# A change to a kernel

A Trainium2 kernel in raw Bass. Each change is traced through the code before it is run; then its result is given, and at the end why.

## The inputs

From the reference program:

~~~python
kernel_name = 'mk_vit_tower_postln_d2_tok_img1024_r4_68bce4'
~~~

The reference program's inputs, by name, type and shape:

~~~text
x: float32 [16, 3, 96, 96]
L0_tok_W: float32 [768, 256]
L0_tok_b: float32 [256]
L0_attn_Wq: float32 [256, 256]
L0_attn_Wk: float32 [256, 256]
L0_attn_Wv: float32 [256, 256]
L0_attn_Wo: float32 [256, 256]
L0_attn_bo: float32 [256]
L0_attn_rel_emb: float32 [32, 16]
L0_ffn_gate_w: bfloat16 [32, 256]
L0_ffn_bias: float32 [32]
L0_ffn_W1: bfloat16 [32, 256, 128]
L0_ffn_W3: bfloat16 [32, 256, 128]
L0_ffn_W2: bfloat16 [32, 128, 256]
L0_ffn_sw1: bfloat16 [128, 256]
L0_ffn_sw3: bfloat16 [128, 256]
L0_ffn_sw2: bfloat16 [256, 128]
L1_attn_w_qkv: float32 [768, 256]
L1_attn_w_out: float32 [256, 256]
L1_attn_b_out: float32 [256]
L1_ffn_phi_w: float32 [2048, 256]
L1_ffn_phi_b: float32 [2048]
L1_ffn_expert_w: float32 [64, 256, 256]
L1_ffn_expert_b: float32 [64, 256]
~~~

## The kernel

This version passes the check below. Parts that the changes do not touch are left out, as marked.

~~~python
from contextlib import ExitStack
import concourse.bass as bass
from concourse import mybir
ALU = mybir.AluOpType
ACT = mybir.ActivationFunctionType
AX = mybir.AxisListType
F32 = mybir.dt.float32
F16 = mybir.dt.float16
BF16 = mybir.dt.bfloat16
U32 = mybir.dt.uint32
I32 = mybir.dt.int32
P = 128
NIMG, SEQ = 16, 36
TOK = NIMG * SEQ
D = 256
KD = D // P
TILES = -(-TOK // P)
TPAD = TILES * P
LAST = TOK - (TILES - 1) * P
HEADS, DH = 16, 16
HH = HEADS // KD
GROUP = NIMG // 2
GT = GROUP * SEQ
SLOT = 64
PAIRS = NIMG // 2
PATCH_K = 768 // P
NEXP, TOPK, CAP = 32, 4, 256
CHUNKS = [(0, 256), (256, TOK - 256)]
SE, SP = 64, 32
NP_ = SE * SP
NPT = NP_ // P
HALF = NP_ // 2
PAIRS_OF_SLOTS = NPT // 2
EPS = 1e-5
TURNED = ((0, 2 * P), (2 * P, TPAD))
SCALE = DH ** -0.5
MOE_W = 2 * KD * P + D
# ... lines 38 to 45 stand in the diff
W_SCALE = 256.0
SPLIT = ((0, 0), (0, 1), (1, 0))
EW_DMA = 2
BUCKETS = 32
CF = {}
CB = {}
_at = 0
for _n, _w in (("ident", P), ("head", HH), ("cmask", SEQ), ("keep", SEQ), ("ones32", 32), ("iota", NEXP),
               ("cos", SEQ), ("sin", SEQ)):
    CF[_n] = (_at, _w)
    _at += _w
CF_W = _at
_at = 0
for _n, _w in (("before", P), ("ones", P), ("bucket", SEQ + SLOT - 1)):
    CB[_n] = (_at, _w)
    _at += _w
CB_W = _at + _at % 2
class Chain:
    def __init__(self, eng, sem):
        self.eng, self.sem, self.n = eng, sem, 0
    def mark(self, ins):
# ... lines 67 to 71 left out
    def link(self, ins):
        self.need(self.mark(ins))
def build(nc, a, out):
    ctx = ExitStack()
    with ctx:
# ... lines 77 to 88 left out
        attn_b = sb("attn_b", [P, D])
# ... lines 90 to 93 left out
        aw = sb("aw", [P, 6, KD, D])
        phi = sb("phi", [P, KD, NP_])
        h = sb("h", [P, TILES, D])
        hT = sb("hT", [P, KD, TPAD])
        xhi = sb("xhi", [P, KD, TPAD], F16)
        xlo = sb("xlo", [P, KD, TPAD], F16)
# ... lines 100 to 102 left out
        ew = sb("ew", [P, EW_SLOTS, KD, D])
        moe_slots = -(-(NEXP + 1) * MOE_W // (2 * KD * D))
        ew_first = EW_SLOTS - moe_slots
        moe_w = ew[:, ew_first:, :, :].rearrange("p a b c -> p (a b c)").bitcast(BF16)[:, 0:(NEXP + 1) * MOE_W]
        moe_w = moe_w.rearrange("p (e w) -> p e w", w=MOE_W)
        R1 = 24800
        r1 = sb("r1", [P, R1])
        def carve(at, *shape):
            n = 1
            for s in shape:
                n *= s
            v = r1[:, at:at + n]
            assert at + n <= R1, (at, shape)
            if len(shape) > 1:
                names = "abcdef"[:len(shape)]
                v = v.rearrange("p (" + " ".join(names) + ") -> p " + " ".join(names),
                                **{x: s for x, s in zip(names[1:], shape[1:])})
            return v
        patches = carve(0, PATCH_K, TOK)
        tokw = carve(PATCH_K * TOK, PATCH_K, D)
        BD = carve(0, 4, GROUP, HH, SEQ)
        at = 4 * GROUP * HH * SEQ
        Vbd = carve(at, NIMG, HEADS // 2, 32); at += NIMG * HEADS // 2 * 32
        xTi = carve(at, KD, NIMG, SLOT); at += KD * NIMG * SLOT
        pads = carve(at, 2, KD, NIMG, SLOT); at += 2 * KD * NIMG * SLOT
        oT = carve(at, KD, TPAD); at += KD * TPAD
        low = at
        pad1 = at - KD * TPAD - KD * NIMG * SLOT
        S0 = carve(pad1, 3, HEADS, SEQ)
        bias0 = carve(at, HEADS, SEQ); at += HEADS * SEQ
        Pb = carve(at, 2, HEADS // 2, 2, SLOT); at += 2 * HEADS * SLOT
        PT = carve(at, 2, HEADS // 2, 2, SEQ); at += 2 * HEADS * SEQ
        sm0 = carve(at, 3, 3, HEADS); at += 9 * HEADS
        at = low
        Qs = carve(at, 2, 4, GT); at += 8 * GT
        E1 = carve(at, 3, 2, 2, 4, SEQ); at += 12 * 4 * SEQ
        dn1 = xhi[:, 0, 0:8 * SEQ].bitcast(F32).rearrange("p (a b) -> p a b", a=2)
        at = 0
        act_s = carve(at, 2, 320); at += 640
        act_p = carve(at, 2, 320); at += 640
        act_m = carve(at, 3, 320); at += 960
        act_r = carve(at, 2, 320); at += 640
        parts = carve(at, PARTS * 3 * 160).bitcast(BF16).rearrange("p (u j n) -> p u j n", u=PARTS, j=3)
        at += PARTS * 3 * 160
        gbc = carve(at, 3, TOK); at += 3 * TOK
        gT = carve(at, TPAD); at += TPAD
        rsc = carve(at, 8, TILES, NEXP); at += 8 * TILES * NEXP
        rmask = carve(at, TILES * NEXP // 2); at += TILES * NEXP // 2
        rmax = carve(at, TILES, 8); at += 8 * TILES
# ... lines 152 to 157 stand in the diff
        Eb = carve(at, 3, HALF)
        Dp = carve(at + 3 * HALF, 3 * HALF).bitcast(F16).rearrange("p (b j n) -> p b j n", b=3, j=2)
        CT = carve(at, 2 * NPT * P).bitcast(F16).rearrange("p (b j n t) -> p b j n t", b=2, j=2, n=NPT)
        at += 2 * NPT * P
        ebr = [None, carve(at, NPT // 2, D)]; at += NPT // 2 * D
        XTt = carve(at, 2, 2, KD, P); at += 4 * KD * P
        Yt = carve(at, NPT, D); at += NPT * D
        Yp = r1[:, at - NPT * D:at].bitcast(F16).rearrange("p (n j d) -> p n j d", n=NPT, j=2)
        ebr[0] = carve(at, NPT // 2, D); at += NPT // 2 * D
# ... lines 167 to 195 stand in the diff
            if name not in S:
                S[name] = sem(name)
            return S[name]
        for n in ("ld_bo1 ld_const ld_attn0 ld_attn1 ld_phi ld_phib ld_gate ld_out "
                  "dve_chain").split():
            s(n)
        ld_moe = [sem(f"ld_moe{i}") for i in range(-(-(NEXP + 1) // MOE_CHUNK))]
        ld_ew = [sem(f"ld_ew{i}") for i in range(EW_SLOTS // EW_DMA)]
        ld_patch = [sem(f"ld_patch{i}") for i in range(PATCH_K)]
        ld_g = [sem(f"ld_g{i}") for i in range(3)]
        ld_eb = [sem(f"ld_eb{i}") for i in range(2)]
        for n in ("hT_mm hT_sb h_tr h_res xTi_ok zero_ok bias_mm bias_ok relp_ok "
                  "q_mm q_sb k_mm kbd_ok kbd_act v_mm v_sb_a v_sb_d sc_mm sc_free mx_ok sub_ok exp_ok rs_ok p_ok "
                  "tr_mm pt_ok av_mm oT_ok wo_mm r_ok var_ok std_ok ln_ok lnT_mm lnT_sb "
                  "route_mm route_sc mask_ok pos_mm g_ok gT_mm gT_sb g_st ab_mm silu_ok p1_ok m_ok hi_ok rest_ok "
                  "mid_ok parts_ok w2_used "
                  "qk_mm qk_act rope_ok x1i q1a_ok q1d_ok q1p_ok v1_mm v1_a v1_d s1_mm e1_ok e1m_ok av1_mm o1_ok "
                  "wo1_mm pC l_mm l_sb mD sD eD rD nD xt_mm xt_sb mC sC eC rC nC xln xtan xtT_mm xtT_sb yh_ok yl_ok ct_lo "
                  "phi_hi phi_lo phib_ok dh_ok dl_ok hh_ok hl_ok spare_ok "
                  "yt_mm yt_sb ct_mm ct_sb y_mm y_sb fin_ok hT_zero xhi_ok").split():
            s(n)
        block = ctx.enter_context(nc.Block())
        def tiles(t):
# ... lines 219 to 224 stand in the diff
        def _(sp):
            for k in range(PATCH_K):
                sp.dma_start(tokw[:, k, :], a["tok_w"][k * P:(k + 1) * P, :]).then_inc(ld_patch[k], 16)
                sp.dma_start(patches[:, k, :], a["patches"][k * P:(k + 1) * P, :]).then_inc(ld_patch[k], 16)
            sp.dma_start(cf[:, :], a["cf"]).then_inc(s("ld_const"), 16)
            sp.dma_start(cb[:, :], a["cb"]).then_inc(s("ld_const"), 16)
            sp.dma_start(tokb[:, :], a["tok_b"]).then_inc(s("ld_const"), 16)
            sp.dma_start(attn_b[:, :], a["bo0"].partition_broadcast(P)).then_inc(s("ld_const"), 16)
            sp.dma_start(route_b[:, :], a["route_b"].partition_broadcast(P)).then_inc(s("ld_const"), 16)
            sp.dma_start(relf[:, 0, :], a["rel_emb"]).then_inc(s("ld_const"), 16)
            for i, n in enumerate(("wq0", "wk0", "wv0", "wo0")):
                sp.dma_start(aw[:, i], a[n].rearrange("(k p) n -> p k n", p=P)).then_inc(s("ld_attn0"), 16)
            sp.dma_start(gate_w[:, :, :], a["gate_w"].rearrange("(k p) n -> p k n", p=P)).then_inc(s("ld_gate"), 16)
            for i, q in enumerate(ld_moe):
                e0 = i * MOE_CHUNK
                e1 = min(e0 + MOE_CHUNK, NEXP + 1)
                sp.dma_start(moe_w[:, e0:e1, :], a["moe_w"][e0:e1].rearrange("e p w -> p e w")).then_inc(q, 16)
            for k in range(KD):
                sp.dma_start(phi[:, k, :], a["phi_w"][k * P:(k + 1) * P, :]).then_inc(s("ld_phi"), 16)
            sp.wait_ge(s("wo_mm"), TILES)
            sp.wait_ge(s("h_res"), 3)
# ... lines 246 to 259 stand in the diff
                    i = e // EW_DMA
                    if i >= len(ld_ew):
                        sp.wait_ge(ld_ew[i % len(ld_ew)], 16)
                    sp.dma_start(expert_at(e, EW_DMA).rearrange("p n k h -> p (n k) h"),
                                 ewd[:, e:e + EW_DMA].rearrange("p n k h -> p (n k) h")).then_inc(ld_ew[i % len(ld_ew)], 16)
            def slot_bias(hf):
                for j in range(4):
# ... lines 267 to 281 stand in the diff
                sp.wait_ge(s("yt_mm"), (e - AGAIN) // 8 + 1)
                load_experts(e, e + EW_DMA)
            outs = 0
            for t in range(TILES):
                sp.wait_ge(s("fin_ok"), t + 1)
                n = tiles(t)
                sp.dma_start(out[t * P:t * P + n, :], h[0:n, t, :]).then_inc(s("ld_out"), 16)
                outs += 16
            sp.wait_ge(s("ld_out"), outs)
        @block.tensor
        def _(pe):
            mm = nc.tensor.matmul
            def proj(b, w, g, dh, src=hT):
                for k in range(KD):
                    m = mm(bank[b][:, 0:GT], aw[:, w, k, dh * P:(dh + 1) * P], src[:, k, g * GT:(g + 1) * GT],
                           start=(k == 0), stop=(k == KD - 1))
                return m
            def values(w, b, signal, first=0):
                for j in range(2):
                    for k in range(KD):
                        m = mm(bank[first + b][:, j * D:(j + 1) * D],
                               xTi[:, k, 4 * b + 2 * j:4 * b + 2 * j + 2, :].rearrange("p i t -> p (i t)"),
                               aw[:, w, k, :], start=(k == 0), stop=(k == KD - 1), skip_group_check=True)
                m.then_inc(s(signal), 1)
            def out_proj(w, signal):
                for t in range(TILES):
                    for k in range(KD):
                        m = mm(rows(0, t), oT[:, k, t * P:(t + 1) * P], aw[:, w, k, :],
# ... lines 310 to 319 left out
            for k in range(PATCH_K):
                pe.wait_ge(ld_patch[k], 32)
                for dh in range(KD):
                    for g in range(2):
                        m = mm(bank[piece(g, dh)][:, 0:GT], tokw[:, k, dh * P:(dh + 1) * P],
                               patches[:, k, g * GT:(g + 1) * GT], start=(k == 0), stop=(k == PATCH_K - 1))
# ... lines 326 to 339 left out
            for t in range(TILES):
# ... lines 341 to 343 left out
                for dh in range(KD):
                    m = nc.tensor.transpose(bank[b][:, (t % 2) * D + dh * P:(t % 2) * D + (dh + 1) * P],
# ... lines 346 to 416 left out
            for t in range(TILES):
                n = 0
                for part in (xhi, xlo):
                    for k in range(KD):
                        m = mm(bank[7][:, t * NEXP:(t + 1) * NEXP], part[:, k, t * P:(t + 1) * P], gate_w[:, k, :],
# ... lines 422 to 437 left out
            def up(u):
# ... lines 439 to 443 left out
                for b in range(2):
                    j = 0
                    for part in (xhi, xlo):
                        for k in range(KD):
                            o = (b * KD + k) * P
                            m = mm(bank[3 + 2 * (u % 2) + b][:, 0:n], moe_w[:, e, o:o + P], part[:, k, t0:t0 + n],
# ... lines 450 to 452 left out
            def down(u):
# ... lines 454 to 458 left out
                for t in range(t0 // P, -(-(t0 + n) // P)):
                    k = tiles(t)
                    for j in range(3):
                        m = mm(rows(0, t)[0:k], parts[:, u % PARTS, j, t * P - t0:t * P - t0 + k],
                               moe_w[:, e, 2 * KD * P:MOE_W], start=(e == 0 and t % 2 == 0 and j == 0),
                               stop=(e == NEXP and j == 2), skip_group_check=True)
                m.then_inc(s("w2_used"), 1)
            for u in range(UNITS + MOE_LAG):
                if u < UNITS:
# ... lines 468 to 483 left out
            def scores1(st):
                u, j = st // 4, st % 4
                g, dh = u // 2, u % 2
                if j == 0:
                    pe.wait_ge(s("rope_ok"), 4 + 2 * dh + g + 1)
# ... lines 489 to 505 left out
                g, dh = u // 2, u % 2
                if st == 0:
                    pe.wait_ge(s("v1_a"), 4)
                    pe.wait_ge(s("v1_d"), 4)
                pe.wait_ge(s("e1m_ok"), st + 1)
                if st >= 2:
                    pe.wait_ge(s("o1_ok"), st - 1)
                for hp in range(4):
                    to = bank[4 + 2 * (st % 2)][32 * hp:32 * hp + 32, :]
                    for im in range(2):
                        mm(to[:, im * SEQ:(im + 1) * SEQ], Vbd[:, g * GROUP + 2 * j + im, dh * 4 + hp, :],
                           E1[:, st % 3, 0, im, hp, :], start=True, stop=True, skip_group_check=True)
                    m = mm(bank[5 + 2 * (st % 2)][32 * hp:32 * hp + 32, 0:2 * SEQ], c["ones32"],
                           E1[:, st % 3, 1, :, hp, :], start=True, stop=True, skip_group_check=True)
                m.then_inc(s("av1_mm"), 1)
            for st in range(18):
                if st < 16:
                    scores1(st)
                if st >= 2:
                    apply1(st - 2)
            pe.wait_ge(s("o1_ok"), 16)
            pe.wait_ge(s("e1_ok"), 16)
# ... lines 528 to 535 stand in the diff
                    n = 2 * u + q
                    if n >= 4:
                        pe.wait_ge(s("l_sb"), n - 3)
                    o = hf * HALF + q * 512
                    mm(bank[n % 4][:, :], cbv["ones"][0:96], phib3[0:96, o:o + 512], start=True, stop=False)
                    for k in range(KD):
                        for i, j in SPLIT:
                            m = mm(bank[n % 4][:, :], (xhi, xlo)[i][:, k, t * P:(t + 1) * P],
                                   phip[:, j, k, o:o + 512], start=False, stop=(k == KD - 1 and i == 1))
                    m.then_inc(s("l_mm"), 1)
            def gather(u):
                hf, t = u // TILES, u % TILES
                pe.wait_ge(s("dl_ok"), u + 1)
                if u == 0:
                    pe.wait_ge(s("hl_ok"), 1)
                if u == TILES:
                    pe.wait_ge(s("xt_sb"), 4)
                k = tiles(t)
                for n in range(8):
                    for i, j in SPLIT:
                        m = mm(bank[4 + n // 2][:, (n % 2) * D:(n % 2 + 1) * D],
# ... lines 557 to 569 left out
            def slots_out(m):
# ... lines 571 to 576 left out
                for i in range(2):
                    for k in range(KD):
                        for j in range(4):
                            x = mm(bank[2 + m % 2][32 * j:32 * j + 32, i * D:(i + 1) * D],
# ... lines 581 to 594 left out
            def combine(t):
# ... lines 596 to 605 left out
                for n in range(NPT):
                    for i, j in SPLIT:
                        m = mm(bank[t % 2][0:k, 0:D], CT[:, t % 2, i, n, 0:k], Yp[:, n, j, :],
# ... lines 609 to 630 left out
        def _(act):
            A = nc.scalar.activation
            def scaled_copies(to, src):
                for hd in range(HH):
                    m = A(to[:, :, hd, :], src, ACT.Copy, scale=c["head"][:, hd:hd + 1])
                return m
            def values_evac(b, im, signal, first=0):
                v = bank[first + b][64 * im:64 * im + 64, :].rearrange("p (j h a d) -> p j h a d", j=2, a=2, d=DH)
                for par in range(2):
                    to = Vbd[64 * par:64 * par + 64, 4 * b:4 * b + 4].rearrange("p (j i) h d -> p j i h d", i=2)
                    m = A(to[:, :, im, :, DH * par:DH * par + DH], v[:, :, :, par, :], ACT.Copy)
                m.then_inc(s(signal), 1)
            roots = [0]
            def std(t0, t1):
                roots[0] += 1
                act.wait_ge(s("var_ok"), roots[0])
                A(ln[:, 1, t0:t1], ln[:, 0, t0:t1], ACT.Sqrt).then_inc(s("std_ok"), 1)
            def high_rows(n):
                for i, (c0, c1) in enumerate(TURNED):
                    act.wait_ge(s("lnT_mm"), 2 * n - 1 + i)
                    for dh in range(KD):
                        A(xhi[:, dh, c0:c1], bank[3 + 2 * i + dh][:, 0:c1 - c0], ACT.Copy).then_inc(s("xhi_ok"), 1)
            def warm(f):
                A(spare[:, 1:2], spare[:, 0:1], f)
            act.wait_ge(s("spare_ok"), 1)
            act.wait_ge(s("ld_const"), 96)
            for i in range(4):
                dh, g = i // 2, i % 2
                act.wait_ge(s("hT_mm"), i + 1)
                A(hT[:, dh, g * GT:(g + 1) * GT], bank[i][:, 0:GT], ACT.Identity,
                  bias=tokb[:, dh:dh + 1]).then_inc(s("hT_sb"), 1)
            for i in range(4):
# ... lines 663 to 666 left out
                A(pads[:, 0, dh, g * GROUP:(g + 1) * GROUP, 0:SEQ],
                  bank[i][:, 0:GT].rearrange("p (i t) -> p i t", i=GROUP), ACT.Copy, scale=SCALE).then_inc(s("q_sb"), 1)
            for g in range(2):
                act.wait_ge(s("k_mm"), 2 * g + 2)
                scaled_copies(BD[:, piece(g, 1)], bank[4 + piece(g, 1)][:, 0:GT].rearrange("p (i t) -> p i t", i=GROUP))\
# ... lines 672 to 675 left out
            def evac_pt(i):
# ... lines 677 to 679 left out
                for b in range(2):
                    m = A(PT[:, i % 2, 4 * b:4 * b + 4],
                          bank[4 + b][:, :].rearrange("p (h i q) -> p h i q", h=4, i=2)[:, :, :, 0:SEQ], ACT.Copy)
                m.then_inc(s("pt_ok"), 1)
            for i in range(PAIRS + 2):
                if i < PAIRS:
                    act.wait_ge(s("sub_ok"), i + 1)
                    A(S0[:, i % 3], S0[:, i % 3], ACT.Exp).then_inc(s("exp_ok"), 1)
# ... lines 688 to 694 left out
            A(rsc[:, 1], bank[7][:, 0:TILES * NEXP].rearrange("p (t e) -> p t e", t=TILES),
# ... lines 696 to 698 left out
            def silu(u):
                act.wait_ge(s("ab_mm"), u + 1)
                if u >= 2:
                    act.wait_ge(s("p1_ok"), u - 1)
                A(act_s[:, u % 2, 0:unit(u)[1]], bank[3 + 2 * (u % 2)][:, 0:unit(u)[1]], ACT.Silu)\
                    .then_inc(s("silu_ok"), 1)
            def high(u):
                act.wait_ge(s("m_ok"), u + 1)
                if u >= PARTS:
                    act.wait_ge(s("w2_used"), u - PARTS + 1)
                n = unit(u)[1]
                A(parts[:, u % PARTS, 0, 0:n], act_m[:, u % 3, 0:n], ACT.Copy).then_inc(s("hi_ok"), 1)
            def middle(u):
                act.wait_ge(s("rest_ok"), u + 1)
                n = unit(u)[1]
                A(parts[:, u % PARTS, 1, 0:n], act_r[:, u % 2, 0:n], ACT.Copy).then_inc(s("mid_ok"), 1)
            for u in range(UNITS + 2):
                if u < UNITS:
                    silu(u)
                if u == 1:
                    act.wait_ge(s("gT_mm"), 1)
                    A(gT[0:NEXP, 0:4 * P], bank[7][0:NEXP, :], ACT.Copy).then_inc(s("gT_sb"), 1)
                    A(gT[0:NEXP, 4 * P:TPAD], bank[0][0:NEXP, 0:P], ACT.Copy).then_inc(s("gT_sb"), 1)
                if 1 <= u <= UNITS:
# ... lines 723 to 728 stand in the diff
            for i, (c0, c1) in enumerate(TURNED):
                act.wait_ge(s("lnT_mm"), 3 + i)
                A(hT[:, 0, c0:c1], bank[3 + 2 * i][:, 0:c1 - c0], ACT.Copy).then_inc(s("lnT_sb"), 1)
            def plain1(u):
                src = Qs[:, 1, u, :].rearrange("p (i t) -> p i t", i=GROUP)
                scaled_copies(BD[:, 2 * u + 1], src).then_inc(s("q1a_ok"), 1)
            for n in range(8):
                g, dh = n % 2, (n // 2) % 2
                act.wait_ge(s("qk_mm"), n + 1)
                src = bank[n][:, 0:GT]
                if n < 4:
                    A(Qs[:, 1, 2 * g + dh, :], src, ACT.Copy).then_inc(s("qk_act"), 1)
                else:
                    if n == 4:
                        act.wait_ge(s("qk_act"), 4)
                        plain1(0)
                        act.wait_ge(s("zero_ok"), 6)
                    A(pads[:, 1, dh, g * GROUP:(g + 1) * GROUP, 0:SEQ], src.rearrange("p (i t) -> p i t", i=GROUP),
                      ACT.Copy).then_inc(s("qk_act"), 1)
            for j in range(4):
                act.wait_ge(s("v1_mm"), j + 1)
# ... lines 750 to 762 stand in the diff
                for kind in range(2):
                    m = A(E1[:, st % 3, kind].rearrange("p a b c -> p (a b c)"),
                          bank[2 * (st % 2) + kind][:, 0:288], ACT.Exp, scale=SCALE)
                m.then_inc(s("e1_ok"), 1)
            std(0, 2)
            std(2, 5)
            warm(ACT.Exp)
            high_rows(3)
            A(hp[:, :, 0, :], h[:, :, :], ACT.Copy).then_inc(s("hh_ok"), 1)
            def exp_c(t):
                act.wait_ge(s("sC"), t + 1)
                A(L[:, t, :], L[:, t, :], ACT.Exp).then_inc(s("eC"), 1)
            def slots_tanh(n):
                if n % 8 == 0:
                    act.wait_ge(s("xln"), n // 8 + 1)
                i = n % 8
                A(Xs[:, n, :], Xs[:, n, :], ACT.Tanh, bias=ln[:, 4, i:i + 1], scale=ln[:, 2, i:i + 1])\
                    .then_inc(s("xtan"), 1)
            def slots_turned(m):
                act.wait_ge(s("xtT_mm"), m + 1)
                if m >= 2:
                    act.wait_ge(s("yt_mm"), m - 1)
                A(XTt[:, m % 2].rearrange("p i a b -> p (i a b)"), bank[m % 2][:, :], ACT.Copy)\
                    .then_inc(s("xtT_sb"), 1)
            def slots_high(q):
                act.wait_ge(s("yt_sb"), 2 * q + 2)
                n = slice(4 * (q % 2), 4 * (q % 2) + 4)
                A(Yp[:, 4 * q:4 * q + 4, 0, :], ebr[q // 2][:, n, :], ACT.Copy).then_inc(s("yh_ok"), 1)
            def weights_turned(t):
                for b in range(4):
# ... lines 793 to 795 left out
                    A(CT[:, t % 2, 0, 4 * b:4 * b + 4].rearrange("p a b -> p (a b)"), bank[4 + b][:, :],
                      ACT.Copy, scale=C_SCALE).then_inc(s("ct_sb"), 1)
            def logits_out(u):
                hf, t = u // TILES, u % TILES
                for q in range(2):
                    o = hf * HALF + q * 512
                    act.wait_ge(s("l_mm"), 2 * u + q + 1)
                    A(L[:, t, o:o + 512], bank[(2 * u + q) % 4][:, :], ACT.Copy, scale=1.0 / W_SCALE)\
                        .then_inc(s("l_sb"), 1)
            def exp_d(u):
                act.wait_ge(s("sD"), u + 1)
                A(Eb[:, u % 3, :], Eb[:, u % 3, :], ACT.Exp).then_inc(s("eD"), 1)
            def high_d(u):
# ... lines 809 to 811 left out
                A(Dp[:, u % 3, 0, :], Eb[:, u % 3, :], ACT.Copy, scale=C_SCALE).then_inc(s("dh_ok"), 1)
# ... lines 813 to 844 left out
        def _(dve):
# ... lines 846 to 848 left out
            def layernorm(signal, counts, groups, k_last):
                for b0, b1 in groups:
                    for b in range(b0, b1):
                        dve.wait_ge(s(signal), counts[b])
                        w, k = (2, P) if b < 2 else (1, k_last)
                        link(V.tensor_tensor(
                            h[0:k, 2 * b:2 * b + w, :], bank[b][0:k, 0:w * D].rearrange("p (t d) -> p t d", t=w),
# ... lines 856 to 861 left out
            def normed(t0, t1, signal):
# ... lines 863 to 870 left out
                for t in range(t0, t1):
                    V.tensor_scalar(h[:, t, :], h[:, t, :], mv[:, t, 0:1], ln[:, 2, t:t + 1], ALU.subtract,
                                    ALU.mult).then_inc(s(signal), 1)
# ... lines 874 to 878 left out
            def low_rows():
                for i, (c0, c1) in enumerate(TURNED):
                    for dh in range(KD):
                        high_count[0] += 1
                        dve.wait_ge(s("xhi_ok"), high_count[0])
                        V.tensor_tensor(xlo[:, dh, c0:c1], bank[3 + 2 * i + dh][:, 0:c1 - c0], xhi[:, dh, c0:c1],
                                        ALU.subtract).then_inc(s("lnT_sb"), 1)
            def newton_step(t0, t1):
                v, y, x = ln[:, 0, t0:t1], ln[:, 2, t0:t1], ln[:, 3, t0:t1]
                link(V.tensor_tensor(x, y, y, ALU.mult))
                link(V.scalar_tensor_tensor(x, x, -0.5, v, ALU.mult, ALU.mult))
                link(V.scalar_tensor_tensor(y, x, 1.5, y, ALU.add, ALU.mult))
            def values_evac(b, im, signal, first=0):
                v = bank[first + b][64 * im:64 * im + 64, :].rearrange("p (j h a d) -> p j h a d", j=2, a=2, d=DH)
# ... lines 893 to 896 left out
            def expand(to, src):
                return V.tensor_tensor(to, src.unsqueeze(2).broadcast_to([P, GROUP, HH, SEQ]),
                                       c["head"].unsqueeze(1).unsqueeze(3).broadcast_to([P, GROUP, HH, SEQ]),
                                       ALU.mult)
# ... lines 901 to 904 left out
            link(V.tensor_tensor(relf[:, 1, :], relf[:, 0, :], relp[0:32, :], ALU.subtract))
            link(V.tensor_copy(relp[32:64, :], relf[:, 1, :]))
            link(V.tensor_copy(sm0[0:32, 0, 0].bitcast(BF16)[:, 0:HEADS], relf[:, 1, :]))
            link(V.tensor_tensor(relf[:, 1, :], relf[:, 1, :], sm0[0:32, 0, 0].bitcast(BF16)[:, 0:HEADS],
                                 ALU.subtract))
# ... lines 910 to 918 left out
            for i in range(3):
                dve.wait_ge(s("h_tr"), i + 1)
                w = 2 if i < 2 else 1
                V.tensor_tensor(h[:, 2 * i:2 * i + w, :],
                                bank[4 + i % 2][:, 0:w * D].rearrange("p (t d) -> p t d", t=w),
                                attn_b[:, :].unsqueeze(1).broadcast_to([P, w, D]), ALU.add).then_inc(s("h_res"), 1)
            dve.wait_ge(s("hT_mm"), 4)
            for g in range(2):
                dve.wait_ge(s("k_mm"), 2 * g + 1)
                expand(BD[:, piece(g, 0)], bank[4 + piece(g, 0)][:, 0:GT].rearrange("p (i t) -> p i t", i=GROUP))\
# ... lines 929 to 976 left out
            link(V.tensor_tensor(rsc[:, 4], rsc[:, 1], rsc[:, 3], ALU.mult))
            link(V.tensor_reduce(rsum[:, 0, :], rsc[:, 4], AX.X, ALU.add))
            link(V.tensor_scalar(rsum[:, 0, :], rsum[:, 0, :], 1e-12, None, ALU.max))
            link(V.reciprocal(rsum[:, 1, :], rsum[:, 0, :]))
            link(V.tensor_tensor(rsc[:, 4], rsc[:, 4], rsum[:, 1, :].unsqueeze(2).broadcast_to([P, TILES, NEXP]),
                                 ALU.mult))
            dve.wait_ge(s("pos_mm"), 1)
            link(V.tensor_scalar(rsc[:, 6], bank[7][:, 0:TILES * NEXP].rearrange("p (t e) -> p t e", t=TILES),
                                 float(CAP), None, ALU.is_lt))
            V.tensor_tensor(rsc[:, 5], rsc[:, 4], rsc[:, 6], ALU.mult).then_inc(s("g_ok"), 1)
            def product(u):
                n = CHUNKS[u % 2][1]
                dve.wait_ge(s("silu_ok"), u + 1)
                if u >= 2:
                    dve.wait_ge(s("m_ok"), u - 1)
                V.tensor_tensor(act_p[:, u % 2, 0:n], bank[4 + 2 * (u % 2)][:, 0:n], act_s[:, u % 2, 0:n],
                                ALU.mult).then_inc(s("p1_ok"), 1)
            def rest(u):
                n = CHUNKS[u % 2][1]
                dve.wait_ge(s("hi_ok"), u + 1)
                V.tensor_tensor(act_r[:, u % 2, 0:n], act_m[:, u % 3, 0:n], parts[:, u % PARTS, 0, 0:n],
                                ALU.subtract).then_inc(s("rest_ok"), 1)
            def low_part(u):
                n = CHUNKS[u % 2][1]
# ... lines 1001 to 1006 stand in the diff
                if u >= 2:
# ... lines 1008 to 1013 stand in the diff
            def by_image(v):
                return v.rearrange("p (i t) -> p i t", i=GROUP)
            for n in range(8):
                g, dh = n % 2, (n // 2) % 2
                dve.wait_ge(s("qk_act"), n + 1)
                if n < 4:
                    src, to = by_image(Qs[:, 1, 2 * g + dh, :]), by_image(Qs[:, 0, 2 * g + dh, :])
                else:
                    src, to = (pads[:, kind, dh, g * GROUP:(g + 1) * GROUP, 0:SEQ] for kind in (1, 0))
                if n == 4:
                    dve.wait_ge(s("zero_ok"), 6)
                swapped, turned_x = by_image(rt[:, n % 2, 0]), by_image(rt[:, n % 2, 1])
                V.tensor_tensor(turned_x, src, c["cos"].unsqueeze(1).broadcast_to([P, GROUP, SEQ]), ALU.mult)
                link(V.stream_shuffle(swapped, src, swap))
                link(V.tensor_tensor(swapped, swapped, c["sin"].unsqueeze(1).broadcast_to([P, GROUP, SEQ]), ALU.mult))
                V.tensor_tensor(to, turned_x, swapped, ALU.add).then_inc(s("rope_ok"), 1)
            dve.wait_ge(s("zero_ok"), 6)
            for j in range(4):
                dve.wait_ge(s("v1_mm"), j + 1)
                values_evac(j, 1, "v1_d", 4)
            def plain1(u):
                dve.wait_ge(s("s1_mm"), 4 * (u - 1))
                expand(BD[:, 2 * (u % 2) + 1], Qs[:, 1, u, :].rearrange("p (i t) -> p i t", i=GROUP))\
                    .then_inc(s("q1d_ok"), 1)
            def out1(st):
                u, j = st // 4, st % 4
                g, dh = u // 2, u % 2
                dve.wait_ge(s("av1_mm"), st + 1)
                link(V.reciprocal(dn1[:, st % 2, :], bank[5 + 2 * (st % 2)][:, 0:2 * SEQ]))
                o = (g * GROUP + 2 * j) * SEQ
                V.tensor_tensor(oT[:, dh, o:o + 2 * SEQ], bank[4 + 2 * (st % 2)][:, 0:2 * SEQ], dn1[:, st % 2, :],
                                ALU.mult).then_inc(s("o1_ok"), 1)
# ... lines 1046 to 1067 stand in the diff
            for t in range(TILES):
                m = V.tensor_tensor(h[:, t, :], h[:, t, :], attn_b[:, :], ALU.add)
            link(m)
            layernorm("wo1_mm", (2, 4, 5), ((0, 1), (1, 3)), P)
            low_rows()
            def max_c(t, hf):
                V.tensor_reduce(smC[:, t, 2 * hf, :],
                                L[:, t, hf * HALF:(hf + 1) * HALF].rearrange("p (n s) -> p s n", s=SP), AX.X,
                                ALU.max).then_inc(s("pC"), 1)
                if hf:
                    dve.wait_ge(s("pC"), TILES + t + 1)
                    V.tensor_tensor(smC[:, t, 0, :], smC[:, t, 0, :], smC[:, t, 2, :], ALU.max).then_inc(s("mC"), 1)
            def sum_c(t):
                dve.wait_ge(s("eC"), t + 1)
                link(V.tensor_reduce(smC[:, t, 1, :], L[:, t, :].rearrange("p (n s) -> p s n", s=SP), AX.X,
                                     ALU.add))
                return ch.mark(V.reciprocal(smC[:, t, 1, :], smC[:, t, 1, :]))
            def norm_c(t, summed):
                ch.need(summed)
                V.tensor_tensor(L[:, t, :].rearrange("p (n s) -> p n s", s=SP),
                                L[:, t, :].rearrange("p (n s) -> p n s", s=SP),
                                smC[:, t, 1, :].unsqueeze(1).broadcast_to([P, SE, SP]),
                                ALU.mult).then_inc(s("nC"), 1)
            def max_d(u):
                hf, t = u // TILES, u % TILES
                dve.wait_ge(s("l_sb"), 2 * u + 2)
                V.tensor_reduce(smD[:, u % 2, 0, :],
                                L[:, t, hf * HALF:(hf + 1) * HALF].rearrange("p (n s) -> p n s", s=SP), AX.X,
# ... lines 1096 to 1103 left out
            def low_d(u):
                dve.wait_ge(s("dh_ok"), u + 1)
                V.scalar_tensor_tensor(Dp[:, u % 3, 1, :], Eb[:, u % 3, :], C_SCALE, Dp[:, u % 3, 0, :], ALU.mult,
                                       ALU.subtract).then_inc(s("dl_ok"), 1)
# ... lines 1108 to 1124 left out
            def slots_norm(hf):
                guess = ln[:, 2, 0:8].bitcast(I32)
                link(V.tensor_scalar(guess, ln[:, 0, 0:8].bitcast(I32), 1, None, ALU.logical_shift_right))
                link(V.tensor_scalar(guess, guess, -1, 0x5F3759DF, ALU.mult, ALU.add))
                for _ in range(3):
                    newton_step(0, 8)
                V.scalar_tensor_tensor(ln[:, 4, 0:8], mv[:, 0:8, 0], -1.0, ln[:, 2, 0:8], ALU.mult, ALU.mult)\
# ... lines 1132 to 1154 left out
            def weights_low(t):
                for b in range(4):
                    dve.wait_ge(s("ct_sb"), 4 * t + b + 1)
                    n = slice(4 * b, 4 * b + 4)
                    V.scalar_tensor_tensor(CT[:, t % 2, 1, n].rearrange("p a b -> p (a b)"), bank[4 + b][:, :],
                                           C_SCALE, CT[:, t % 2, 0, n].rearrange("p a b -> p (a b)"), ALU.mult,
                                           ALU.subtract).then_inc(s("ct_lo"), 1)
# ... lines 1162 to 1180 left out
            for t in range(TILES):
# ... lines 1182 to 1187 left out
                V.scalar_tensor_tensor(h[0:k, t, :], bank[t % 2][0:k, 0:D], 1.0 / C_SCALE, h[0:k, t, :], ALU.mult,
# ... lines 1189 to 1197 left out
        def _(pool):
# ... lines 1199 to 1211 left out
            def norm0(i):
# ... lines 1213 to 1215 left out
                G.tensor_tensor(Pb[:, i % 2].rearrange("p a b c -> p (a b) c")[:, :, 0:SEQ], S0[:, i % 3],
                                bcast(sm0[:, i % 3, 2, :]), ALU.mult).then_inc(s("p_ok"), 1)
            for i in range(PAIRS + 1):
                if i < PAIRS:
                    pool.wait_ge(s("mx_ok"), i + 1)
                    G.tensor_tensor(S0[:, i % 3], S0[:, i % 3], bcast(sm0[:, i % 3, 0, :]), ALU.subtract)\
# ... lines 1222 to 1224 left out
            for u in range(UNITS):
# ... lines 1226 to 1233 left out
                G.tensor_tensor(act_m[:, u % 3, 0:n], act_p[:, u % 2, 0:n], gbc[:, (e - 1) % 3, t0:t0 + n],
                                ALU.mult).then_inc(s("m_ok"), 1)
            pool.wait_ge(s("w2_used"), UNITS)
# ... lines 1237 to 1243 left out
            def rotated1(u):
                if u >= 2:
                    pool.wait_ge(s("s1_mm"), 4 * (u - 1))
                pool.wait_ge(s("rope_ok"), (1, 3, 2, 4)[u])
                src = Qs[:, 0, u, :].rearrange("p (i t) -> p i t", i=GROUP)
                G.tensor_tensor(BD[:, 2 * (u % 2)], src.unsqueeze(2).broadcast_to([P, GROUP, HH, SEQ]),
                                c["head"].unsqueeze(1).unsqueeze(3).broadcast_to([P, GROUP, HH, SEQ]),
                                ALU.mult).then_inc(s("q1p_ok"), 1)
            rotated1(0)
            rotated1(1)
            for st in range(16):
                pool.wait_ge(s("e1_ok"), st + 1)
                v = E1[:, st % 3, 0].rearrange("p a b c -> p (a b) c")
                G.tensor_tensor(v, v, c["keep"].unsqueeze(1).broadcast_to([P, 8, SEQ]), ALU.mult)\
# ... lines 1258 to 1262 left out
            def sub_d(u):
# ... lines 1264 to 1267 left out
                G.tensor_tensor(by_expert(Eb[:, u % 3]), by_expert(L[:, t, hf * HALF:(hf + 1) * HALF]),
                                smD[:, u % 2, 0, :].unsqueeze(2).broadcast_to([P, HALF // SP, SP]),
                                ALU.subtract).then_inc(s("sD"), 1)
            def norm_d(u):
                pool.wait_ge(s("rD"), u + 1)
                G.tensor_tensor(by_expert(Eb[:, u % 3]), by_expert(Eb[:, u % 3]),
                                smD[:, u % 2, 1, :].unsqueeze(2).broadcast_to([P, HALF // SP, SP]),
                                ALU.mult).then_inc(s("nD"), 1)
            def sub_c(t):
                pool.wait_ge(s("mC"), t + 1)
                pool.wait_ge(s("sD"), TILES + t + 1)
                G.tensor_tensor(by_expert(L[:, t, :]), by_expert(L[:, t, :]),
                                smC[:, t, 0, :].unsqueeze(1).broadcast_to([P, SE, SP]),
                                ALU.subtract).then_inc(s("sC"), 1)
            pool.wait_ge(s("hh_ok"), 1)
            G.tensor_tensor(hp[:, :, 1, :], h[:, :, :], hp[:, :, 0, :], ALU.subtract).then_inc(s("hl_ok"), 1)
# ... lines 1284 to 1288 left out
            def slots_low(q):
                pool.wait_ge(s("yh_ok"), q + 1)
                n = slice(4 * (q % 2), 4 * (q % 2) + 4)
                G.tensor_tensor(Yp[:, 4 * q:4 * q + 4, 1, :], ebr[q // 2][:, n, :], Yp[:, 4 * q:4 * q + 4, 0, :],
                                ALU.subtract).then_inc(s("yl_ok"), 1)
# ... lines 1294 to 1299 left out
NAMES = ["patches", "tok_w", "tok_b", "wq0", "wk0", "wv0", "wo0", "bo0", "rel_emb", "gate_w", "route_b", "moe_w",
         "wq1", "wk1", "wv1", "wo1", "bo1", "phi_w", "phi_b", "expert_w", "expert_b", "cf", "cb"]
def constants(np):
# ... lines 1303 to 1328 left out
    for part in range(3):
        for i in range(BUCKETS):
            b("bucket")[part * BUCKETS + i] = (bucket == i)
    return cf, cb
def kernel(**inputs):
# ... lines 1334 to 1345 left out
    q1, k1, v1 = qkv[:, 0:D], qkv[:, D:2 * D], qkv[:, 2 * D:3 * D]
    cf, cb = constants(_np)
    host = {
# ... lines 1349 to 1357 left out
        "wo1": i["L1_attn_w_out"].T, "bo1": i["L1_attn_b_out"],
        "phi_w": i["L1_ffn_phi_w"].T, "phi_b": i["L1_ffn_phi_b"],
        "expert_w": i["L1_ffn_expert_w"],
        "expert_b": i["L1_ffn_expert_b"].reshape(NPT, 4, D).transpose(1, 0, 2).reshape(4, NPT * D),
# ... lines 1362 to 1369 left out
    out = nc.dram_tensor("out_0_dram", (TOK, D), _mybir.dt.float32, kind="ExternalOutput").ap()
    vit_tower(nc, *args, out)
    r = _run(nc, [arrays], core_ids=[0])
    return r.results[0]["out_0_dram"].reshape(NIMG, SEQ, D)
~~~

## The check

Each version is built for the chip and then run in the instruction-level simulator with its race detector on. The run must end, and the outputs must be finite and agree with the reference within bounds. A version can fail by a data race, a semaphore race, a deadlock, NaN or inf, wrong values, a read of memory that it has not written, or a refusal by the build. The simulator fills memory that was never written with NaN and refuses most reads of bytes that still belong to an earlier tile. The race detector takes semaphore waits and drains, with what follows from them, as order. Queue order serves between TensorE's matmuls and transposes, except in the row-tile case below; on another engine it does not order a compute instruction's write after an earlier compute instruction's read, whatever the distance. It also counts as data races, when nothing orders them, two engines on one PSUM bank and 32-partition quadrant, reads included; two matmuls from different row tiles of one tiling mode into one bank and quadrant; and two Pool instructions in which different Q7 cores both read or both write the same 16 partitions, the cores being counted from each operand's start partition. A wait on an engine's compute instruction covers its earlier compute instructions. Most reads of SBUF or PSUM bytes last written under another tensor's name are refused, padding included.

## Change 1, to the kernel above

~~~diff
--- before.py
+++ after.py
@@ -38,8 +38,8 @@
 MOE_CHUNK = 3
 PARTS = 4
 MOE_LAG = 4
-PHI_AT = (3, 6, 9, 12)
-BIAS_AT = 10
+PHI_FIRST = 8
+BIAS_FIRST = PHI_FIRST + 16
 UNITS = 2 * (NEXP + 1)
 EW_SLOTS = 32
 C_SCALE = 1024.0
@@ -152,6 +152,7 @@
         ridx = carve(at, TILES, 8); at += 8 * TILES
         req = carve(at, TILES, NEXP, TOPK); at += TILES * NEXP * TOPK
         rsum = carve(at, 2, TILES); at += 2 * TILES
+        phib = carve(at, NP_); at += NP_
         maskb = rmask.bitcast(BF16).rearrange("p (t e) -> p t e", t=TILES)
         at = 0
         L = carve(at, TILES, NP_); at += TILES * NP_
@@ -167,29 +168,28 @@
         smD = carve(at, 2, 2, HALF // SP); at += 4 * HALF // SP
         smC = carve(at, TILES, 3, SP); at += 3 * TILES * SP
         Xs = Yt
-        AW_SLOTS, PHI_SLOTS, BIAS_SLOTS = 6, NP_ // D, NP_ // (KD * D)
-        LOW = EW_SLOTS - PHI_SLOTS - BIAS_SLOTS - BIAS_SLOTS // 2
-        HALF_BIAS = EW_SLOTS - PHI_SLOTS - BIAS_SLOTS // 2
+        AW_SLOTS, PHI_SLOTS, BIAS_SLOTS = 6, NP_ // D, NP_ // (2 * KD * D)
+        PARTS_AT = 8
+        UPPER_AT = PARTS_AT + PHI_SLOTS + BIAS_SLOTS
         def slot_floats(e0, e1):
             return ew[:, e0:e1].rearrange("p a b c -> p (a b c)")
-        phip = slot_floats(EW_SLOTS - PHI_SLOTS, EW_SLOTS).bitcast(F16).rearrange("p (j k n) -> p j k n", j=2, k=KD)
-        phib = slot_floats(LOW, HALF_BIAS)
-        phib3 = slot_floats(HALF_BIAS, EW_SLOTS - PHI_SLOTS).bitcast(BF16)
-        rt = slot_floats(EW_SLOTS - PHI_SLOTS, EW_SLOTS)[:, 0:4 * GT].rearrange("p (b i n) -> p b i n", b=2, i=2)
+        phip = slot_floats(PARTS_AT, PARTS_AT + PHI_SLOTS).bitcast(F16)\
+            .rearrange("p (j k n) -> p j k n", j=2, k=KD)
+        phib3 = slot_floats(PARTS_AT + PHI_SLOTS, UPPER_AT).bitcast(BF16)
+        rt = slot_floats(EW_SLOTS - 4, EW_SLOTS)[:, 0:4 * GT].rearrange("p (b i n) -> p b i n", b=2, i=2)
         phi_slots = phi[:, :, :].rearrange("p k n -> p (k n)").rearrange("p (s k h) -> p s k h", k=KD, h=D)
         hp = hT[:, :, :].rearrange("p k n -> p (k n)").bitcast(F16).rearrange("p (t j d) -> p t j d", t=TILES, j=2)
-        FIRST = LOW + PHI_SLOTS + AW_SLOTS
-        AGAIN = FIRST + EW_SLOTS - LOW
+        PHI_E = PARTS_AT
+        UPPER_E = PHI_E + PHI_SLOTS
+        AW_E = UPPER_E + EW_SLOTS - UPPER_AT
+        MIDDLE_E = AW_E + AW_SLOTS
+        AGAIN = MIDDLE_E + UPPER_AT - PARTS_AT
         def expert_at(e, n=1):
-            if e < LOW:
-                return ew[:, e:e + n]
-            if e < LOW + PHI_SLOTS:
-                return phi_slots[:, e - LOW:e - LOW + n]
-            if e < FIRST:
-                return aw[:, e - LOW - PHI_SLOTS:e - LOW - PHI_SLOTS + n]
-            if e < AGAIN:
-                return ew[:, e - FIRST + LOW:e - FIRST + LOW + n]
-            return ew[:, e - AGAIN:e - AGAIN + n]
+            e %= AGAIN
+            for first, place, at in ((MIDDLE_E, ew, PARTS_AT), (AW_E, aw, 0), (UPPER_E, ew, UPPER_AT),
+                                     (PHI_E, phi_slots, 0), (0, ew, 0)):
+                if e >= first:
+                    return place[:, at + e - first:at + e - first + n]
         gT_dram = nc.dram_tensor("gT_scratch", [NEXP, TOK], F32, kind="Internal").ap()
         S = {}
         def s(name):
@@ -219,6 +219,8 @@
             return P if t < TILES - 1 else LAST
         def rows(b, t):
             return bank[b + t // 2][:, (t % 2) * D:(t % 2 + 1) * D]
+        def eighth(q):
+            return q // 4, slice(q % 4 * 512, (q % 4 + 1) * 512)
         def piece(g, dh):
             return dh * 2 + g
         @block.sync
@@ -246,14 +248,13 @@
             for i, n in enumerate(("wq1", "wk1", "wv1", "wo1")):
                 sp.dma_start(aw[:, i], a[n].rearrange("(k p) n -> p k n", p=P)).then_inc(s("ld_attn1"), 16)
             sp.wait_ge(s("gT_sb"), 2)
+            sp.dma_start(phib[0:96, :], a["phi_b"].partition_broadcast(96)).then_inc(s("ld_phib"), 16)
             sp.dma_start(gT_dram, gT[0:NEXP, 0:TOK]).then_inc(s("g_st"), 16)
             sp.wait_ge(s("g_st"), 16)
             for e in range(NEXP):
                 if e >= 3:
                     sp.wait_ge(s("m_ok"), 2 * (e - 1))
                 sp.dma_start(gbc[:, e % 3, :], gT_dram[e].partition_broadcast(P)).then_inc(ld_g[e % 3], 16)
-            sp.wait_ge(s("w2_used"), UNITS)
-            sp.dma_start(attn_b[:, :], a["bo1"].partition_broadcast(P)).then_inc(s("ld_bo1"), 16)
             ewd = a["expert_w"].rearrange("n (k p) h -> p n k h", p=P)
             def load_experts(e0, e1):
                 for e in range(e0, e1, EW_DMA):
@@ -267,15 +268,19 @@
                     sp.dma_start(ebr[hf][32 * j:32 * j + 32].rearrange("p n d -> p (n d)"),
                                  a["expert_b"][j, hf * NPT // 2 * D:(hf + 1) * NPT // 2 * D]
                                  .partition_broadcast(32)).then_inc(ld_eb[hf], 16)
-            sp.dma_start(phib[0:96, :], a["phi_b"].partition_broadcast(96)).then_inc(s("ld_phib"), 16)
-            load_experts(0, LOW)
-            sp.wait_ge(s("phi_lo"), 4)
-            load_experts(LOW, LOW + PHI_SLOTS)
+            load_experts(0, PHI_E)
+            sp.wait_ge(s("phi_lo"), 8)
+            load_experts(PHI_E, UPPER_E)
+            sp.wait_ge(s("w2_used"), UNITS)
+            sp.dma_start(attn_b[:, :], a["bo1"].partition_broadcast(P)).then_inc(s("ld_bo1"), 16)
+            load_experts(UPPER_E, AW_E - 4)
+            sp.wait_ge(s("rope_ok"), 8)
+            load_experts(AW_E - 4, AW_E)
             sp.wait_ge(s("wo1_mm"), TILES)
-            load_experts(LOW + PHI_SLOTS, FIRST)
+            load_experts(AW_E, MIDDLE_E)
             slot_bias(0)
             sp.wait_ge(s("l_mm"), 4 * TILES)
-            load_experts(FIRST, AGAIN)
+            load_experts(MIDDLE_E, AGAIN)
             sp.wait_ge(s("xt_mm"), 2 * TILES)
             slot_bias(1)
             for e in range(AGAIN, SE, EW_DMA):
@@ -528,8 +533,8 @@
             out_proj(3, "wo1_mm")
             turn(2 * TILES)
             pe.wait_ge(s("lnT_sb"), 12)
-            pe.wait_ge(s("phi_lo"), 4)
-            pe.wait_ge(s("phib_ok"), 1)
+            pe.wait_ge(s("phi_lo"), 8)
+            pe.wait_ge(s("phib_ok"), 4)
             def logits(u):
                 hf, t = u // TILES, u % TILES
                 for q in range(2):
@@ -723,6 +728,11 @@
                     high(u - 1)
                 if u >= 2:
                     middle(u - 2)
+                if u in range(PHI_FIRST, PHI_FIRST + 16, 2):
+                    k, o = eighth((u - PHI_FIRST) // 2)
+                    if u == PHI_FIRST:
+                        act.wait_ge(s("ld_phi"), 32)
+                    A(phip[:, 0, k, o], phi[:, k, o], ACT.Copy, scale=W_SCALE).then_inc(s("phi_hi"), 1)
             std(0, 2)
             std(2, 5)
             warm(ACT.Exp)
@@ -750,13 +760,6 @@
                 values_evac(j, 0, "v1_a", 4)
             plain1(1)
             for st in range(16):
-                if st in PHI_AT:
-                    q = PHI_AT.index(st)
-                    if q == 0:
-                        act.wait_ge(s("ld_phi"), 32)
-                        act.wait_ge(s("rope_ok"), 8)
-                    o = slice(q % 2 * HALF, (q % 2 + 1) * HALF)
-                    A(phip[:, 0, q // 2, o], phi[:, q // 2, o], ACT.Copy, scale=W_SCALE).then_inc(s("phi_hi"), 1)
                 act.wait_ge(s("s1_mm"), st + 1)
                 if st >= 3:
                     act.wait_ge(s("av1_mm"), st - 2)
@@ -1001,6 +1004,28 @@
                 dve.wait_ge(s("mid_ok"), u + 1)
                 V.tensor_tensor(parts[:, u % PARTS, 2, 0:n], act_r[:, u % 2, 0:n], parts[:, u % PARTS, 1, 0:n],
                                 ALU.subtract).then_inc(s("parts_ok"), 1)
+            def split_phi(u):
+                if u in range(PHI_FIRST + 1, PHI_FIRST + 17, 2):
+                    q = (u - PHI_FIRST) // 2
+                    k, o = eighth(q)
+                    dve.wait_ge(s("phi_hi"), q + 1)
+                    V.scalar_tensor_tensor(phip[:, 1, k, o], phi[:, k, o], W_SCALE, phip[:, 0, k, o], ALU.mult,
+                                           ALU.subtract).then_inc(s("phi_lo"), 1)
+                step = u - BIAS_FIRST
+                if 0 <= step < 28:
+                    step, o = step % 7, slice(step // 7 * 512, (step // 7 + 1) * 512)
+                    rows = slice(*((0, 96), (0, 96), (0, 96), (32, 64), (64, 96), (64, 96), (64, 96))[step])
+                    b, part = phib[rows, o], phib3[rows, o]
+                    if u == BIAS_FIRST:
+                        dve.wait_ge(s("ld_phib"), 16)
+                    if step == 0:
+                        link(V.tensor_scalar(b, b, W_SCALE / 32, None, ALU.mult))
+                    elif step in (2, 5):
+                        link(V.tensor_tensor(b, b, part, ALU.subtract))
+                    elif step < 6:
+                        link(V.tensor_copy(part, b))
+                    else:
+                        V.tensor_copy(part, b).then_inc(s("phib_ok"), 1)
             for u in range(UNITS + 2):
                 if u < UNITS:
                     product(u)
@@ -1008,6 +1033,7 @@
                     low_part(u - 2)
                 if 1 <= u <= UNITS:
                     rest(u - 1)
+                split_phi(u)
             layernorm("w2_used", (UNITS - 1, UNITS, UNITS), ((0, 1), (1, 3)), LAST)
             turned(2)
             swap = [i ^ 1 for i in range(32)]
@@ -1046,22 +1072,6 @@
             for st in range(17):
                 if st >= 1:
                     out1(st - 1)
-                if st - 1 in PHI_AT:
-                    q = PHI_AT.index(st - 1)
-                    dve.wait_ge(s("phi_hi"), q + 1)
-                    o = slice(q % 2 * HALF, (q % 2 + 1) * HALF)
-                    V.scalar_tensor_tensor(phip[:, 1, q // 2, o], phi[:, q // 2, o], W_SCALE, phip[:, 0, q // 2, o],
-                                           ALU.mult, ALU.subtract).then_inc(s("phi_lo"), 1)
-                if st == BIAS_AT:
-                    dve.wait_ge(s("ld_phib"), 16)
-                    link(V.tensor_scalar(phib[0:96, :], phib[0:96, :], W_SCALE / 32, None, ALU.mult))
-                    link(V.tensor_copy(phib3[0:96, :], phib[0:96, :]))
-                    link(V.tensor_tensor(phib[0:96, :], phib[0:96, :], phib3[0:96, :], ALU.subtract))
-                if st == BIAS_AT + 2:
-                    link(V.tensor_copy(phib3[32:64, :], phib[32:64, :]))
-                    link(V.tensor_copy(phib3[64:96, :], phib[64:96, :]))
-                    link(V.tensor_tensor(phib[64:96, :], phib[64:96, :], phib3[64:96, :], ALU.subtract))
-                    V.tensor_copy(phib3[64:96, :], phib[64:96, :]).then_inc(s("phib_ok"), 1)
                 if st in (4, 8):
                     plain1(st // 4 + 1)
             dve.wait_ge(s("ld_bo1"), 16)
~~~

### Trace

1. The hunks in order.
   - Constants: `PHI_FIRST = 8` and `BIAS_FIRST = 24` replace `PHI_AT` and `BIAS_AT`.
   - `phib` moves from `ew` to `r1`, after `rsum`.
   - `phip`, `phib3` and `rt` move within `ew`; `expert_at` gets a new slot order.
   - `eighth(q)` is added.
   - SP: the `phib` load comes earlier, and the expert loads are regrouped behind `phi_lo` 8, `w2_used`, `rope_ok` 8, `wo1_mm` and `l_mm`.
   - PE: waits become `phi_lo` 8 and `phib_ok` 4.
   - ACT: eight high-part copies join the expert loop; the four in the attention loop go, with their waits on `ld_phi` and `rope_ok`.
   - DVE: `split_phi(u)` is added to the expert loop; the attention-loop block goes.

2. Layout of `ew`. A slot is `KD*D` = 512 floats. `MOE_W` = 2*2*128+256 = 768 bf16 = 384 floats. `moe_slots` = ceil(33*768/1024) = 25, so `ew_first` = 7, and expert e lies at floats 384e to 384e+384 counted from slot 7. `PHI_SLOTS` = 8, `BIAS_SLOTS` = 2. Hence `phip` is slots 8-15, floats 512-4608 on that scale (experts 1 to 11). `phib3` is slots 16-17, floats 4608-5632 (experts 12 to 14). Both now lie over expert weights in use during the loop, so every write needs its expert finished.

3. Expert order. `unit(u)` is left out, but `start=(e == 0 ...)`, `stop=(e == NEXP ...)`, `CHUNKS[u % 2]` and SP's wait `m_ok` 2*(e-1) fit ascending experts, e = u//2. PE runs `up(u)`, with `down` lagging by `MOE_LAG` = 4.

4. Expert slots and SP. `PHI_E` 8, `UPPER_E` 16, `AW_E` 30, `MIDDLE_E` 36, `AGAIN` 46. `load_experts(0, 8)` writes slots 0-7; slot 7 covers experts 0 and 1, and SP has already seen `m_ok` 60, long after them. Slots 18-27 are loaded after `w2_used` equals `UNITS`. `rt` needs 4*288 = 1152 floats in slots 28-31, reloaded after `rope_ok` 8. The middle slots wait for `l_mm` 20, the last logit matmul. No cycle appears: `phi_lo` comes from the expert loop, and SP has finished the gate loads that feed that loop before waiting on it.

5. `phib` in `r1`: the running sum reaches 9258 after `rsum`, so it takes floats 9258-11306, inside R1 and within `Vbd` (9216-13312). The load follows `gT_sb` 2, after layer 0's attention. Does layer 1 find its zero blocks in `Vbd`? The Pool lines after `w2_used` that raise `zero_ok` are left out; this stays undetermined.

6. High parts on ACT. Copy q runs at u = 8+2q and writes floats 512+256q to 768+256q. First: q=0 at u=8, floats 512-768, expert 1. Just before it, `high(7)` waits `w2_used` 4, so `down(3)`, expert 1's second chunk, is done. Middle: q=3 at u=14, floats 1280-1536, expert 3; `high(13)` waits `w2_used` 10, past unit 7. Last: q=7 at u=22, floats 2304-2560, expert 6; `w2_used` 18 covers unit 13. All high writes are ordered after their readers.

7. Bias on DVE. Step 1 of the first quarter, u=25, writes floats 4608-4864, which is all of expert 12's up weights. `product(25)` has waited `silu_ok` 26, hence `up(25)`. The second quarter, u=32, writes 4864-5120, experts 12 and 13; `rest(31)` follows `hi_ok` 32, hence `w2_used` 28, unit 27. The seven steps keep the old row ranges and order, and the last signals four times, matching `phib_ok` 4. These close.

8. Low parts on DVE. `phip[:, 1, k, o]` is j=1, four slots further: floats 2560+256q to 2816+256q, written at u = 9+2q. Is the expert there finished? For q=0, u=9: floats 2560-2816 are expert 6's down weights and the first third of expert 7. Expert 6 is units 12 and 13. At u=9 the strongest wait before it, through `rest(8)`, is `hi_ok` 9, hence `w2_used` 5, which is unit 4. So these weights are overwritten before their first use. The wait `phi_hi` only orders the high copy.

9. Is that an ordered wrong write or a race? `down(12)` must have the parts of unit 12, signalled by `parts_ok` from DVE's trip 14, after trip 9, so that read is ordered after the write and gets wrong data. The weight DMA is another matter: experts 6-8 are chunk 2 with its own `ld_moe[2]`. DVE has no printed wait on it. PE's wait lines in `up` are left out, so whether PE has passed that wait by trip 9 cannot be read.

10. Later low parts against PE reads. q=4, u=17: floats 3584-3840 are expert 9 (3456-3840), read by `up(18)` and `up(19)`. `up(18)` writes bank 3 again (`3 + 2 * (u % 2)`), whose previous reader pair is `silu(16)` and `product(16)`; that reuse demands unit 16's product, on DVE's trip 16, one before the write of trip 17. `product(17)` waits only for `up(17)`. So `up(18)` on PE and the DVE write are free to overlap on the same bytes. q=5, u=19: floats 3840-4096 are expert 10's up weights, against `up(20)`, which needs only `product(18)`. q=6, u=21 does the same to expert 11's first 128 floats with `up(22)`. Nothing printed makes the PE reads follow these writes or the writes follow the reads. Separate engines are ordered only by semaphores, as the Trainium skill's overview states.

11. Last low trip, q=7, u=23: floats 4352-4608, expert 11. `product(23)` has covered `up(23)`, but the down weights at 4480-4608 are lost before `down(22)`. The values would thus be wrong as well.

12. Forecast: the low halves of `phip` land on experts 6 to 11 too early. The overwrites make the result wrong on every schedule, and the unordered pairs of DVE writes with `up(18)`, `up(20)` and `up(22)`, perhaps also with the weight DMA, should be reported first by the race detector, before outputs are compared. The remaining hunks close apart from the hidden zeroing of `Vbd`.

Verdict before the run: it fails with a data race (chance of passing: 3 in 100).

### Result

The version failed with a data race.

~~~text
RaceCondition: Single-core race (core 0)
WRITE(sb_ew) without proper synchronization with prior op READ(sb_ew) which is PE instruction #690, but this WRITE is only synchronized with PE instructions through #662.
Prior Instruction I-1060 :  PE Matmult out=[dt.float32@bank6_set:[[512, 128], [1, 320]]] in=[dt.float16@sb_xhi_set+256:[[1280, 128], [1, 320]], dt.bfloat16@sb_ew_set+14336:[[32768, 128], [1, 128]]] start_tensor_calc=True stop_tensor_calc=False tile_size=(128, 128) tile_position=(0, 0) 
Current Instruction I-4730 : DVE TensorScalarPtr wait:S[phi_hi]>=5 out=[dt.float16@sb_ew_set+14336:[[32768, 128], [1, 512]]] in=[dt.float32@sb_phi_set+2048:[[4096, 128], [1, 512]], 256, dt.float16@sb_ew_set+10240:[[32768, 128], [1, 512]]] op0=AluOpType.mult reverse0=False op1=AluOpType.subtract reverse1=False apply_transpose=False is_tensor_scalar_addr=False is_scalar_tensor_tensor=True is_tensor_tensor_scan=False negate_second_output=False  update:S[phi_lo]++1
~~~

## Trying a fix

Step 10 found this. `phi_hi` 5 is the low write q=4 in trip 17; PE #690, bank 6, 320 columns, is `up(19)` on expert 9. Step 8's early overwrites share the cause. Low writes need experts 6 to 11 finished; moving `PHI_FIRST` orders all eight through `hi_ok`.

~~~diff
--- before.py
+++ after.py
@@ -39,5 +39,5 @@
 PARTS = 4
 MOE_LAG = 4
-PHI_FIRST = 8
+PHI_FIRST = 20
 BIAS_FIRST = PHI_FIRST + 16
 UNITS = 2 * (NEXP + 1)
~~~

Trip u follows `down(u - 5)`. The low write q now runs at 21+2q, so q=0 follows unit 16 (15 needed) and q=6 follows unit 28 (23 needed). The bias steps run in trips 36 to 63, inside the loop and before trip 67, which the last `down` needs; a clearing of `Vbd` after `w2_used` would therefore follow them. The main risk is whether the left-out Pool lines clear all of `Vbd` where `phib` lay. Chance of passing: 84 in 100.

The patched version passed the check.

The pass bears out the forecast: the low writes now follow the last `down` of every expert under them. Closest is q=0, which follows unit 16 where 15 is needed. This cures the fault and keeps the split in the expert loop. It gives up the earlier start, for the high copies and bias steps too, though those were safe. A DVE wait on `w2_used` before each low write in its old trip would not do. In trip 9 it would wait for unit 15, whose parts DVE makes only in trip 17, so the kernel would deadlock. The patched version was not run on a chip.

## Why change 1 failed

The deciding rule is in the Trainium skill's overview: engines are ordered only by semaphores. The waits in `high` protect the high half's place, not the low half four slots further. In the kernel before the change the low writes ran after `layernorm("w2_used", ...)`, with all units done. A chip would be harmed: expert 6's down weights are overwritten before `down(12)` by the order of the code itself.

The trace in hindsight. The forecast before the run was right, and step 10 decided it. Step 12 listed `up(18)`, `up(20)` and `up(22)`; the message names `up(19)`, which step 10 has as a reader of the same expert. The bank-reuse argument in step 10 and the weight-load doubt in step 9 rested on left-out lines. Step 10 also misplaces one reader: `product(16)` reads bank 4, not bank 3, but `up(18)` writes both banks, so the argument is unchanged. The message names no DMA, though the writes q=0 to q=3 came earlier, so that doubt is likely empty. The doubt of step 5 about `Vbd` closes in the simulator: `phib` stays in `r1` in the patched version, which passed. The wrong values of steps 8 and 11 were not run to an output, and the patched version does not have them.

To carry over. When scratch is overlaid on weights that a loop is still consuming, compute for every half of the scratch which expert lies under it at that trip, and compare its last unit with the strongest wait behind the write.
